# A change to a kernel

A Trainium2 kernel in raw Bass. Each change is traced through the code before it is run; then its result is given, and at the end why.

## The inputs

The reference program's inputs, by name, type and shape:

~~~text
x: float32 [2, 1024, 256]
ctx_1024: float32 [2, 77, 256]
mask_Bx1xS2_bk0: bool [2, 1, 77]
mask_BxSxS2_ik0: int32 [2, 1024, 77]
g_xattn: float32 [2]
g_ffn: float32 [2]
L0_xattn_W_out: float32 [256, 256]
L0_xattn_scale: float32 []
L0_xattn_log_C: float32 []
L0_ffn_router_w: float32 [8, 256]
L0_ffn_w1: float32 [256, 3072]
L0_ffn_w2: float32 [3072, 256]
L1_xattn_W_kv: float32 [256, 512]
L1_xattn_b_kv: float32 [512]
L1_xattn_W_q: float32 [256, 256]
L1_xattn_b_q: float32 [256]
L1_xattn_W_o: float32 [256, 256]
L1_xattn_b_o: float32 [256]
L1_ffn_U1: float32 [256, 64]
L1_ffn_V1: float32 [64, 1024]
L1_ffn_b1: float32 [1024]
L1_ffn_U2: float32 [1024, 64]
L1_ffn_V2: float32 [64, 256]
L1_ffn_b2: float32 [256]
~~~

## The kernel

This version passes the check below. Parts that the changes do not touch are left out, as marked.

~~~python
# ... lines 1 to 4 stand in the diff
F32R = mybir.dt.float32r
BF16 = mybir.dt.bfloat16
I32 = mybir.dt.int32
U8 = mybir.dt.uint8
ALU = mybir.AluOpType
ACT = mybir.ActivationFunctionType
AX = mybir.AxisListType
P = 128
B, S, E = 2, 1024, 256
H, DH = 16, 16
KEYS = 77
G = 2
HG = H // G
PAIRS = HG // 2
KM = P // 2
KL = KEYS - KM
RL = KL * HG
NC = PAIRS + 1
ROWS = KEYS * HG
T = 512
NT = T // P
NB = S // T
BL = B * NB
KE = E // P
WIDTHS = [256] * 4 + [512] * 4
NX = len(WIDTHS)
# ... lines 31 to 35 left out
RANK = 64
# ... lines 37 to 39 left out
EPS = 1e-5
CG = G * NC
SC, DEN, TURN, OUT, PRJ = (0, 1), (2, 3), 4, (5, 6), (7, 3)
# ... lines 43 to 55 stand in the diff
    return (1, 2, 0)[n % 3] if part == LAST else (1, 2, 0, 3)[n % 4]
def output_banks(part, n):
    return (5, 6) if n % 2 == 0 else (7, 3) if part == LAST or (part == FIRST and n < 5) else (4, 7)
# ... lines 59 to 62 left out
def flamingo(nc, x, ctx_rows, ctx_t, mask0, mask1, gates, logc, scale0, w_out_t, router_t, w1, w2, wk, wv, bk, bv,
             wq, bq, wo, bo, u1, v1, b1, u2, v2, b2, consts, out):
    stack = ExitStack()
    with stack:
        def sb(name, shape, dt=F32):
            return stack.enter_context(nc.sbuf_tensor(name, shape, dt))
        def sem(name):
# ... lines 70 to 76 stand in the diff
        minus_half, eps_sb = sb("minus_half", [P, NT]), sb("eps_sb", [P, NT])
        unit_raw = sb("unit_raw", [P, 2, KE + UC, UW])
        unit_h, unit_l = sb("unit_h", [P, 2, KE + UC, UW], F32R), sb("unit_l", [P, 2, KE + UC, UW], F32R)
        rt_raw, rth, rtl = sb("rt_raw", [P, KE, NX]), sb("rth", [P, KE, NX], F32R), sb("rtl", [P, KE, NX], F32R)
        w_out_sb, wo_sb = sb("w_out_sb", [P, KE, E]), sb("wo_sb", [P, KE, E])
        wqh, wql = sb("wqh", [P, KE, E], F32R), sb("wql", [P, KE, E], F32R)
# ... lines 83 to 94 stand in the diff
        ebias = sb("ebias", [P, B, 2])
        mbias = sb("mbias", [P, BL * NT, KEYS], BF16)
        mbT = sb("mbT", [KEYS, B * S], BF16)
        kdh, kdl = sb("kdh", [P, B, G, ROWS], F32R), sb("kdl", [P, B, G, ROWS], F32R)
        vd = sb("vd", [P, 2 * B, 2, E])
        xs = sb("xs", [P, BL * NT, E])
# ... lines 101 to 105 left out
        pr, gl = work[:], work[:, 0:4, :]
        ur, hf = work[:, 0:4, :], work[:, 4:8, :]
        wide = unit_raw[:].rearrange("p s k n -> p (s k n)")
        mask1_sb = wide[:, 0:BL * NT * KEYS].bitcast(I32).rearrange("p (t n) -> p t n", n=KEYS)
        wq_raw = wide[:, 3 * T:4 * T].rearrange("p (k n) -> p k n", k=KE)
        wide = xs[:, 2 * NT:, :].rearrange("p t n -> p (t n)")
        minus_raw, key_raw = wide[0:32, 0:G * ROWS], wide[0:KEYS, G * ROWS:(G + 1) * ROWS]
        v1_raw = work[:, 8:10, :].rearrange("p a n -> p (a n)")
# ... lines 114 to 120 stand in the diff
        hh, hl = (split[:, n].rearrange("p a g n -> p (a g) n") for n in range(2))
        ph, pl = split[:, 0, :, 0], split[:, 1, :, 0]
        mx, mxl, mxs = sb("mx", [P, NT, H]), sb("mxl", [P, NT, H]), sb("mxs", [P, NT, 2, H])
# ... lines 124 to 129 stand in the diff
        def tile_of(banks, t):
            return bank[:, banks[t // 2], (t % 2) * E:(t % 2 + 1) * E]
        gates_loaded, gates_ready = sem("gates_loaded"), sem("gates_ready")
        consts_loaded, context_loaded, weights_loaded = sem("consts_loaded"), sem("context_loaded"), sem("weights_loaded")
        vd_loaded, mask1_loaded = sem("vd_loaded"), sem("mask1_loaded")
        x_loaded = [sem(f"x_loaded{i}") for i in range(BL)]
        cleared, ready, pool_ready = sem("cleared"), sem("ready"), sem("pool_ready")
        keys_split, keys_act = sem("keys_split"), sem("keys_act")
        kd_ready, vd_ready = [sem(f"kd_ready{l}") for l in range(2 * B)], sem("vd_ready")
        carried, carried_pool, chain = sem("carried"), sem("carried_pool"), sem("chain")
        kv_done, kv_copied = sem("kv_done"), sem("kv_copied")
        unit_loaded = [sem("unit_loaded0"), sem("unit_loaded1")]
        unit_high, unit_low = sem("unit_high"), sem("unit_low")
        stat, aggr, vare, rstd_done, xn_done = sem("stat"), sem("aggr"), sem("vare"), sem("rstd_done"), sem("xn_done")
        turned, turned_high, turned_low = sem("turned"), sem("turned_high"), sem("turned_low")
        scored = [sem("scored0"), sem("scored1")]
# ... lines 146 to 151 stand in the diff
        added = [sem("added0"), sem("added1")]
        routed, logits, logits_turned = sem("routed"), sem("logits"), sem("logits_turned")
        odds, comb_ready = sem("odds"), sem("comb_ready")
        hidden, rectified, squared = sem("hidden"), sem("rectified"), sem("squared")
        high, low, down, mixed = sem("high"), sem("low"), sem("down"), sem("mixed")
        q_done, q_high, q_low = sem("q_done"), sem("q_high"), sem("q_low")
        rowscores, rowmax, rowrest, restmax = sem("rowscores"), sem("rowmax"), sem("rowrest"), sem("restmax")
        split_max, max_turned, max_ready = sem("split_max"), sem("max_turned"), sem("max_ready")
        biased = sem("biased")
        low1, low1_high, low1_low = sem("low1"), sem("low1_high"), sem("low1_low")
        inner, gelu_done, low2, low2_copied = sem("inner"), sem("gelu_done"), sem("low2"), sem("low2_copied")
        ffn_done, res_done = sem("ffn_done"), sem("res_done")
        stored = sem("stored")
# ... lines 165 to 197 left out
        def spread_keys(engine, b, l):
            for g in range(G):
                for dst, src in ((kdh, kh), (kdl, kl)):
# ... lines 201 to 206 left out
                    ins = engine.tensor_tensor(dst[:, b, g, PAIRS * P:ROWS].rearrange("p (k h) -> p k h", h=HG),
# ... lines 208 to 211 left out
        def _(sp):
            xv = x.rearrange("b (t p) e -> p (b t) e", p=P)
            ov = out.rearrange("b (t p) e -> p (b t) e", p=P)
            def load_x(i):
                sp.dma_start(xs[:, i * NT:(i + 1) * NT, :], xv[:, i * NT:(i + 1) * NT, :]).then_inc(x_loaded[i], 16)
            load_x(0)
            sp.dma_start(cst[:], consts[:, 0:C_MINUS]).then_inc(consts_loaded, 16)
            for b in range(B):
                sp.dma_start(cT[:, b], ctx_t[b].rearrange("(k p) n -> p k n", p=P)).then_inc(context_loaded, 16)
            sp.dma_start(gate_raw[:], gates.partition_broadcast(P)).then_inc(gates_loaded, 16)
            sp.dma_start(cap[:, 0:1], logc.partition_broadcast(P)).then_inc(gates_loaded, 16)
            sp.dma_start(scale_raw[:], scale0.partition_broadcast(P)).then_inc(gates_loaded, 16)
            sp.wait_ge(cleared, 2)
            for b in range(B):
                for part, (k0, n, heads) in enumerate(((0, KM, 2), (KM, KL, HG))):
                    src = mask0[b, k0:k0 + n].unsqueeze(1).unsqueeze(1).to_broadcast([n, heads, 1])
                    sp.dma_start(mask0_sb[0:n * heads, b, part:part + 1], src).then_inc(context_loaded, 16)
                    src = ctx_rows[b, k0:k0 + n, :].unsqueeze(1).to_broadcast([n, heads, E])
                    sp.dma_start(vd[0:n * heads, b, part, :], src).then_inc(vd_loaded, 16)
            load_x(1)
# ... lines 232 to 238 stand in the diff
            sp.dma_start(rt_raw[:], router_t.rearrange("(k p) n -> p k n", p=P)).then_inc(mask1_loaded, 16)
            sp.dma_start(wq_raw, wq.rearrange("(k p) n -> p k n", p=P)).then_inc(mask1_loaded, 16)
            for half in range(2):
                rs = slice(half * RANK, (half + 1) * RANK)
                sp.dma_start(v1_raw[rs], v1).then_inc(mask1_loaded, 16)
                sp.dma_start(v2_sb[rs, :], v2).then_inc(mask1_loaded, 16)
            for dst, src in ((bq_sb, bq), (b1_sb, b1)):
                sp.dma_start(dst[:], src).then_inc(mask1_loaded, 16)
            for dst, src in ((bo_rows, bo), (b2_rows, b2)):
                sp.dma_start(dst[:], src.partition_broadcast(P)).then_inc(mask1_loaded, 16)
            sp.dma_start(key_raw, consts[0:KEYS, C_KEY:C_END]).then_inc(mask1_loaded, 16)
            for dst, src in ((wo_sb, wo), (u1_sb, u1), (u2_sb, u2)):
                sp.dma_start(dst[:], src.rearrange("(k p) n -> p k n", p=P)).then_inc(mask1_loaded, 16)
            sp.wait_ge(ready, 3)
            load_x(2)
            load_x(3)
            sp.wait_ge(ready, 8)
# ... lines 256 to 272 left out
        def _(pe):
# ... lines 274 to 277 left out
            def turn(s, i, k):
                if (s, i) not in order:
                    return
                pe.wait_ge(xn_done, NT * (norm_at[s, i] + 1))
                n = KE * order[s, i] + k
                if n:
                    pe.wait_ge(turned_low, n)
                if k == 0 and s == 2 and i:
                    pe.wait_ge(*((q_low, G) if i == 1 else (max_ready, i)))
                if k == 0 and s == 3:
                    pe.wait_ge(*((restmax, G * (i + 3) + 1) if i + 3 < BL else (max_ready, BL)))
                for t in range(NT):
                    ins = pe.transpose(bank[:, TURN, t * P:(t + 1) * P],
                                       xn[:, slot[s, i], t, k * P:(k + 1) * P], ident)
                ins.then_inc(turned, 1)
# ... lines 293 to 295 left out
            def scores(a, i, g, c):
                b, r = i // NB, rows_of(c)
                n = CG * i + NC * g + c
                s = bank[0:r, SC[n % 2], :]
                if n >= 2:
                    pe.wait_ge(capped if a == 0 else prob[1], n - 1)
                if a == 1 and i and n % CG == 0:
                    pe.wait_ge(max_ready, i + 1)
                if a == 1 and g == 1 and c < 2 and i + 1 < BL:
                    pe.wait_ge(rowmax, G * NT * (i + 2))
                ks = slice(P * c, P * c + r)
                if a == 0:
                    ins = split3(s, kdh[:, b, g, ks], kdl[:, b, g, ks], xTh[:, i, g, :], xTl[:, i, g, :], True, True)
                else:
                    pe.matmul(s, rows_of_key[:, ks], mbT[:, i * T:(i + 1) * T], start=True, stop=False,
                              skip_group_check=True)
                    split3(s, kdh[:, b, g, ks], kdl[:, b, g, ks], qh[:, i % 2, g, :], ql[:, i % 2, g, :], False, False)
                    ins = pe.matmul(s, minus_head[:, g, ks], mxT[:, i % 2, :], start=False, stop=True,
                                    skip_group_check=True)
                ins.then_inc(scored[a], 1)
            def weigh(a, i, g):
# ... lines 317 to 319 left out
                if i:
                    pe.wait_ge(normed[a], G * (i - 1) + g + 1)
                if i and g:
# ... lines 323 to 342 stand in the diff
                w = w_out_sb if a == 0 else wo_sb
                pe.wait_ge(normed[a], G * (i + 1))
                if i:
                    pe.wait_ge(added[a], NT * i)
                if a == 1:
                    pe.wait_ge(restmax, G * min(i + 3, BL))
                for t in range(NT):
                    for g in range(G):
                        ins = pe.matmul(tile_of(PRJ, t), at[:, g, t * P:(t + 1) * P], w[:, g, :],
                                        start=(g == 0), stop=(g == G - 1))
                    if t % 2:
                        ins.then_inc(projected[a], 1)
            def prepare_keys():
                pe.wait_ge(weights_loaded, 16 * 5)
                for b in range(B):
                    for g in range(G):
                        for k in range(KE):
                            ins = pe.matmul(bank[:, DEN[b], g * 128:g * 128 + KEYS], wk_sb[:, k, g * P:(g + 1) * P],
                                            cT[:, b, k, :], start=(k == 0), stop=(k == KE - 1))
                    ins.then_inc(kv_done, 1)
            def prepare_values(b):
                pe.wait_ge(keys_split, b + 1)
                for part, r in enumerate((P, RL)):
                    for k in range(KE):
                        ins = pe.matmul(bank[0:r, OUT[b], part * E:(part + 1) * E],
# ... lines 368 to 370 left out
            def prepare_mask(b):
                pe.wait_ge(ready, 4)
                pe.wait_ge(kv_copied, 2)
                for t in range(NB * NT):
                    ins = pe.transpose(bank[:, PRJ[b], :].bitcast(BF16)[0:KEYS, t * P:(t + 1) * P],
                                       mbias[:, b * NB * NT + t, :], ident_b[:])
                ins.then_inc(kv_done, 1)
            def attend0():
                for i in range(BL):
# ... lines 380 to 385 left out
                    if i == BL - 1:
                        pe.wait_ge(ready, 9)
                        route(0)
                    scores(0, i, 0, 2)
                    weigh(0, i - 1, 1)
                    if i == 0:
# ... lines 392 to 397 stand in the diff
                    scores(0, i, 1, 0)
                    if i == 0:
                        prepare_values(1)
                    scores(0, i, 1, 1)
                    turn(1, i - 2, 0)
                    scores(0, i, 1, 2)
                    turn(1, i - 2, 1)
                    if i == 0:
                        pe.wait_ge(kv_copied, 4)
                    weigh(0, i, 0)
                    if i == 0:
# ... lines 409 to 414 stand in the diff
                        pe.wait_ge(kv_copied, 6)
            def attend1():
                for i in range(BL):
                    last = i + 1 == BL
                    scores(1, i, 0, 0)
                    scores(1, i, 0, 1)
                    if not last:
                        queries(i + 1, 0)
                    scores(1, i, 0, 2)
                    weigh(1, i - 1, 1)
# ... lines 425 to 430 stand in the diff
                    scores(1, i, 1, 0)
                    turn(3, i - 2, 0)
                    scores(1, i, 1, 1)
                    scores(1, i, 1, 2)
                    turn(3, i - 2, 1)
# ... lines 436 to 443 stand in the diff
            def queries(i, g):
                xT_ready(2, i)
                if g or i:
                    pe.wait_ge(q_low, G * i + g)
                for k in range(KE):
                    gs = slice(g * P, (g + 1) * P)
                    ins = split3(bank[:, TURN, :], wqh[:, k, gs], wql[:, k, gs], xTh[:, i, k, :], xTl[:, i, k, :],
                                 k == 0, k == KE - 1)
                ins.then_inc(q_done, 1)
            def row_scores(i):
# ... lines 454 to 456 left out
                if i == 0:
                    xT_ready(2, 1)
                    pe.wait_ge(mixed, 2 * NT + UNITS * BL * NT)
                for g in range(G):
# ... lines 461 to 474 left out
                    for t in range(NT):
# ... lines 476 to 478 left out
                        ins = pe.matmul(o, qh[:, i % 2, g, t * P:(t + 1) * P], kdh[:, b, g, PAIRS * P:ROWS],
                                        start=False, stop=True)
                    ins.then_inc(rowrest, 1)
            def turn_max(i):
# ... lines 483 to 485 left out
                for t in range(NT):
                    ins = pe.transpose(bank[0:32, TURN, t * P:(t + 1) * P],
                                       mxs[:, t, :, :].rearrange("p a h -> p (a h)"), ident)
                ins.then_inc(max_turned, 1)
            def first_product(part, n):
                pair, c = divmod(n, UC)
                s, i = ORDER[part][pair % len(ORDER[part])]
                for k in range(KE):
                    ws = slice(c * P, (c + 1) * P)
                    ins = split3(bank[:, hidden_bank(part, n), :], unit_h[:, s, k, ws], unit_l[:, s, k, ws],
                                 xTh[:, i, k, :], xTl[:, i, k, :], k == 0, k == KE - 1)
                ins.then_inc(hidden, 1)
            def route(i):
                xT_ready(1, i if i in (0, BL - 1) else BL - 2)
                if i:
                    pe.wait_ge(odds, i)
                for k in range(KE):
                    ins = split3(bank[0:NX, TURN, :], rth[:, k, :], rtl[:, k, :], xTh[:, i, k, :], xTl[:, i, k, :],
                                 k == 0, k == KE - 1)
                ins.then_inc(routed, 1)
                pe.wait_ge(logits, i + 1)
                for t in range(NT):
                    ins = pe.transpose(bank[:, TURN, t * NX:(t + 1) * NX], lg[0:NX, t * P:(t + 1) * P],
                                       ident[0:NX, 0:NX])
                ins.then_inc(logits_turned, 1)
            def expert_step(v, part, step):
# ... lines 512 to 528 left out
                for t in range(NT):
                    ts = slice(t * P, (t + 1) * P)
                    ins = split3(tile_of(output_banks(part, pair), t), hh[:, n, ts], hl[:, n, ts],
# ... lines 532 to 534 left out
            def low_rank_in(i):
# ... lines 536 to 540 left out
                for k in range(KE):
                    xf = (xTh[:, i, k, :], xTl[:, i, k, :])
                    for m, part in enumerate(xf):
                        ins = pe.matmul(bank[k * RANK:(k + 1) * RANK, DEN[0], :], u1_sb[:, k, :], part.bitcast(F32),
                                        start=(m == 0), stop=(m == 1), skip_group_check=True)
                ins.then_inc(low1, 1)
            def low_rank_out(i):
# ... lines 548 to 554 left out
                for t in range(NT):
                    ins = pe.matmul(tile_of(PRJ, t), qq[:, i % 2, t * P:(t + 1) * P], v2_sb[:], start=True, stop=True)
                    if t % 2:
                        ins.then_inc(ffn_done, 1)
            def low_rank(i):
                for n in range(NF + 2):
# ... lines 561 to 570 left out
                    if n >= 3 and n % 2:
                        pe.wait_ge(gelu_done, NF * i + n - 1)
                        for j in (n - 3, n - 2):
                            rs = slice(RANK * (j % 2), RANK * (j % 2) + RANK)
                            ins = pe.matmul(bank[rs, OUT[i % 2], :], u2_sb[:, j, :], gl[:, j % 4, :],
                                            start=(j < 2), stop=(j >= NF - 2), skip_group_check=True)
                        ins.then_inc(low2, 1)
                    if n == 3:
                        low_rank_out(i - 1)
                    if n == 5:
                        low_rank_in(i + 1)
            pe.wait_ge(consts_loaded, 16)
# ... lines 583 to 600 stand in the diff
                expert_step(0, FIRST, step)
                if step == 3:
                    turn(1, BL - 1, 0)
                elif step == 4:
                    turn(1, BL - 1, 1)
# ... lines 606 to 625 left out
            pe.wait_ge(kd_ready[B], 1)
            pe.wait_ge(kd_ready[B + 1], 1)
            row_scores(0)
            turn_max(0)
            pe.wait_ge(max_ready, 1)
            attend1()
# ... lines 632 to 637 stand in the diff
                low_rank(i)
                if i == 0:
                    turn(3, BL - 1, 0)
                    turn(3, BL - 1, 1)
            low_rank_out(BL - 1)
        @block.scalar
        def _(act):
            def turned_high_copy(s, i, k):
                if (s, i) not in order:
                    return
                n = KE * order[s, i] + k
                act.wait_ge(turned, n + 1)
                nc.scalar.activation(xTh[:, i, k, :], bank[:, TURN, :], ACT.Copy).then_inc(turned_high, 1)
            def cap_scores(i, n):
                g, c = divmod(n, NC)
                r = rows_of(c)
                act.wait_ge(scored[0], CG * i + n + 1)
                if CG * i + n >= 2:
                    act.wait_ge(prob[0], CG * i + n - 1)
                nc.scalar.activation(th[0:r, n % 2, :], bank[0:r, SC[n % 2], :], ACT.Tanh,
                                     scale=scale_q[0:r, :]).then_inc(capped, 1)
            def exponent(a, i, n):
# ... lines 660 to 665 left out
                if i:
                    act.wait_ge(weighed[a], G * (i - 1) + g + 1)
                if a == 0:
                    act.wait_ge(capped, CG * i + n + 1)
                    part = c // PAIRS
                    nc.scalar.activation(pr[0:r, n, :], th[0:r, n % 2, :], ACT.Exp, scale=cap[0:r, 1:2],
                                         bias=ebias[0:r, i // NB, part:part + 1]).then_inc(prob[0], 1)
                else:
# ... lines 674 to 679 stand in the diff
                                     bias=bq_sb[:, g:g + 1]).then_inc(q_high, 1)
            def copy_max(i):
                act.wait_ge(max_turned, i + 1)
                nc.scalar.activation(mxT[:, i % 2, :], bank[0:32, TURN, :], ACT.Copy).then_inc(max_ready, 1)
            def route_odds(i):
                act.wait_ge(routed, i + 1)
                nc.scalar.activation(lg[0:NX, :], bank[0:NX, TURN, :], ACT.Copy).then_inc(logits, 1)
                act.wait_ge(logits_turned, i + 1)
                nc.scalar.activation(route_sb[:, 0, i * NT:(i + 1) * NT, :].rearrange("p t e -> p (t e)"),
                                     bank[:, TURN, 0:NT * NX], ACT.Exp, scale=-1.0).then_inc(odds, 1)
            def rectify(part, n, at_step):
                act.wait_ge(hidden, at_step)
                nc.scalar.activation(ur[:, n % 4, :], bank[:, hidden_bank(part, n), :], ACT.Relu).then_inc(rectified, 1)
            def hidden_high(part, n, at_step):
                act.wait_ge(squared, at_step)
                if part != FIRST or n >= 4:
                    act.wait_ge(down, at_step - (2 if part == LAST and STEPS <= n < SPAN else 4))
                nc.scalar.activation(hh[:, hidden_slot(part, n), :], hf[:, n % 4, :], ACT.Copy).then_inc(high, 1)
# ... lines 698 to 702 left out
            def low_rank_high(i):
# ... lines 704 to 706 left out
                nc.scalar.activation(ph[:, i % 2, :], bank[:, DEN[0], :], ACT.Copy).then_inc(low1_high, 1)
# ... lines 708 to 712 left out
            nc.scalar.mul(scale_q[:], scale_raw[:], DH ** -0.5).then_inc(gates_ready, 1)
            turned_high_copy(0, 0, 0)
            turned_high_copy(0, 0, 1)
            act.wait_ge(gates_ready, 4)
            act.wait_ge(chain, 1)
            for i in range(BL):
                for n in range(CG):
                    cap_scores(i, n)
# ... lines 721 to 726 stand in the diff
                        route_odds(0)
# ... lines 728 to 741 stand in the diff
                    turned_high_copy(1, BL - 1, 0)
                elif step == 4:
                    turned_high_copy(1, BL - 1, 1)
# ... lines 745 to 759 left out
            turned_high_copy(2, 1, 0)
            turned_high_copy(2, 1, 1)
            copy_max(0)
            for i in range(BL):
# ... lines 764 to 769 stand in the diff
                        queries_high(i + 1, n - 1)
                    if n == 7 and not last:
                        copy_max(i + 1)
                    if n >= 8:
# ... lines 774 to 781 stand in the diff
                    act.wait_ge(inner, m + 1)
                    if m >= 4:
                        act.wait_ge(low2, (m - 4) // 2 + 1)
# ... lines 785 to 792 left out
        def _(pool):
            def rsqrt(s, i):
# ... lines 795 to 799 left out
                nc.gpsimd.tensor_tensor(veps[:], mv[:, :, 1], eps_sb[:], ALU.add).then_inc(vare, 1)
# ... lines 801 to 854 left out
        def _(dve):
            v = nc.vector
            chained = [0]
            def link(ins):
                chained[0] += 1
                ins.then_inc(chain, 1)
                dve.wait_ge(chain, chained[0])
            def norm(s, i):
# ... lines 863 to 883 left out
                last = [m for m in norms[:n] if slot[m] == slot[s, i]]
                if last:
                    dve.wait_ge(turned, KE * (order[last[-1]] + 1))
                for t in range(NT):
                    v.tensor_scalar(xn[:, slot[s, i], t, :], xs[:, i * NT + t, :], mv[:, t, 0:1], rstd[:, t:t + 1],
                                    ALU.subtract, ALU.mult).then_inc(xn_done, 1)
            def turned_low_part(s, i, k):
                if (s, i) not in order:
                    return
# ... lines 893 to 907 stand in the diff
                if a == 1:
                    dve.wait_ge(biased, bias_at[2, i])
                for t in range(NT):
                    dve.wait_ge(projected[a], NT // 2 * i + t // 2 + 1)
                    row = xs[:, i * NT + t, :]
                    v.scalar_tensor_tensor(out=row, in0=tile_of(PRJ, t), scalar=gate[:, 2 * a:2 * a + 1], in1=row,
                                           op0=ALU.mult, op1=ALU.add).then_inc(added[a], 1)
            def square(part, n, at_step):
                dve.wait_ge(rectified, at_step)
                if part != FIRST or n >= 4:
                    dve.wait_ge(high, at_step - 4)
                    dve.wait_ge(low, at_step - 4)
                v.tensor_tensor(hf[:, n % 4, :], bank[:, hidden_bank(part, n), :], ur[:, n % 4, :],
                                ALU.mult).then_inc(squared, 1)
            def hidden_low(part, n, at_step):
                dve.wait_ge(high, at_step)
                m = hidden_slot(part, n)
                v.tensor_tensor(hl[:, m, :], hf[:, n % 4, :], hh[:, m, :].bitcast(F32), ALU.subtract).then_inc(low, 1)
            def choose(t0, t1):
# ... lines 927 to 930 left out
                m1, k1, m2, k2, den, inv, ginv, _ = (rone[:, i, tiles] for i in range(8))
# ... lines 932 to 980 left out
            def queries_low(i, g):
                dve.wait_ge(q_high, G * i + g + 1)
                v.scalar_tensor_tensor(out=ql[:, i % 2, g, :], in0=bank[:, TURN, :], scalar=bq_sb[:, g:g + 1],
                                       in1=qh[:, i % 2, g, :].bitcast(F32), op0=ALU.add,
                                       op1=ALU.subtract).then_inc(q_low, 1)
# ... lines 986 to 1012 left out
            def result(i):
# ... lines 1014 to 1016 left out
                for t in range(NT):
                    dve.wait_ge(ffn_done, NT // 2 * i + t // 2 + 1)
                    row = xs[:, i * NT + t, :]
                    v.scalar_tensor_tensor(out=row, in0=tile_of(PRJ, t), scalar=gate[:, 3:4], in1=row,
                                           op0=ALU.mult, op1=ALU.add).then_inc(res_done, 1)
            def widen(b):
                link(v.tensor_copy(ctx_wide[:, :, 0:P].rearrange("p k (n h) -> p k n h", h=2),
                                   cT[:, b, :, 0:KM].unsqueeze(3).to_broadcast([P, KE, KM, 2])))
                v.tensor_copy(ctx_wide[:, :, P:P + RL].rearrange("p k (n h) -> p k n h", h=HG),
                              cT[:, b, :, KM:KEYS].unsqueeze(3).to_broadcast([P, KE, KL, HG])).then_inc(keys_split, 1)
            def layer1_context():
# ... lines 1028 to 1031 left out
                v.tensor_scalar(mbias[:], mask1_sb, 0.0, MASKED, ALU.is_equal, ALU.mult).then_inc(ready, 1)
                for b in range(B):
                    dve.wait_ge(kv_done, b + 1)
                    for g in range(G):
                        link(v.tensor_scalar(k1[:, b, g, :], bank[:, DEN[b], g * 128:g * 128 + KEYS],
                                             bk_sb[:, g:g + 1], None, ALU.add))
                    link(v.tensor_copy(kh[:, B + b], k1[:, b]))
                    v.tensor_tensor(kl[:, B + b], k1[:, b], kh[:, B + b].bitcast(F32),
# ... lines 1040 to 1046 stand in the diff
                        widen(b + 1)
                v.tensor_copy(rth[:], rt_raw[:]).then_inc(ready, 1)
                v.tensor_copy(wqh[:], wq_raw).then_inc(ready, 1)
# ... lines 1050 to 1057 left out
            v.memset(vd[:], 0.0).then_inc(cleared, 1)
            norm(0, 0)
            dve.wait_ge(consts_loaded, 16)
            dve.wait_ge(context_loaded, 16 * 3 * B)
            v.tensor_copy(kh[:, 0:B], cT[:]).then_inc(keys_act, 1)
            dve.wait_ge(keys_act, 1)
            v.tensor_tensor(kl[:, 0:B], cT[:], kh[:, 0:B].bitcast(F32), ALU.subtract).then_inc(keys_act, 1)
# ... lines 1065 to 1067 left out
            turned_low_part(0, 0, 1)
            dve.wait_ge(gates_ready, 4)
            link(v.tensor_scalar(ebias[:], mask0_sb[:], REMOVED, cap[:, 2:3], ALU.mult, ALU.add))
            norm(0, 1)
            for i in range(BL):
                turned_low_part(0, i + 1, 0)
# ... lines 1074 to 1086 stand in the diff
                        dve.wait_ge(kv_done, 2 * B + b + 1)
                        v.tensor_copy(mbT[:, b * S:(b + 1) * S],
# ... lines 1089 to 1101 stand in the diff
            choose(0, AT - NT)
            for step in range(SPAN):
                if step:
                    prepare_hidden(0, FIRST, step)
                if step % UC == UC - 1:
                    mix(0, FIRST, step // UC)
# ... lines 1108 to 1120 left out
            for step in range(SPAN):
# ... lines 1122 to 1133 left out
                elif step == 13:
                    queries_low(0, 1)
            turned_low_part(2, 1, 0)
            turned_low_part(2, 1, 1)
            row_max(0)
            norm(2, 2)
            for i in range(BL):
# ... lines 1141 to 1152 stand in the diff
                turned_low_part(2, i + 2, 1)
                norm(3, i - 1)
# ... lines 1155 to 1160 stand in the diff
            norm(3, BL - 1)
            for i in range(BL):
                result(i - 1)
                low_rank_low(i + 1)
                dve.wait_ge(low2, NF // 2 * (i + 1))
                v.tensor_copy(qq[:, i % 2, :], bank[:, OUT[i % 2], :]).then_inc(low2_copied, 1)
# ... lines 1167 to 1170 left out
def kernel(**inputs):
# ... lines 1172 to 1181 left out
    main = row < PAIRS * P
    key_of_row = _np.where(main, row % P // 2, KM + (row - PAIRS * P) // HG)
    head_of_row = _np.where(main, row // P * 2 + row % 2, (row - PAIRS * P) % HG)
    consts = _np.zeros((P, C_END), _np.float32)
    consts[:, C_EYE:C_SAME2] = _np.eye(P)
# ... lines 1187 to 1193 stand in the diff
    consts[0:KEYS, C_KEY:C_END] = _np.arange(KEYS)[:, None] == key_of_row[None, :]
    named = {
        "x": a["x"],
# ... lines 1197 to 1225 left out
    for name, v in named.items():
        v = _np.ascontiguousarray(v)
        arrays[f"in_{name}"] = v
        args.append(nc.dram_tensor(f"in_{name}", v.shape, _mybir.dt.from_np(v.dtype), kind="ExternalInput").ap())
    args.append(nc.dram_tensor("out_0", (B, S, E), F32, kind="ExternalOutput").ap())
# ... lines 1231 to 1233 left out
~~~

## The check

Each version is built for the chip and then run in the instruction-level simulator with its race detector on. The run must end, and the outputs must be finite and agree with the reference within bounds. A version can fail by a data race, a semaphore race, a deadlock, NaN or inf, wrong values, a read of memory that it has not written, or a refusal by the build. The simulator fills memory that was never written with NaN and refuses most reads of bytes that still belong to an earlier tile.

## Change 1, to the kernel above

~~~diff
--- before.py
+++ after.py
@@ -1,4 +1,5 @@
 from contextlib import ExitStack
+import numpy as np
 import concourse.bass as bass
 from concourse import mybir
 F32 = mybir.dt.float32
@@ -43,13 +44,12 @@
 FIRST, MIDDLE, LAST = range(3)
 SPAN = 2 * STEPS
 AHEAD = 3
-ORDER = [[(0, 0), (0, 1), (0, 2), (1, 0), (0, 3), (1, 1), (1, 2), (1, 3)],
+ORDER = [[(0, 0), (0, 1), (1, 0), (0, 2), (0, 3), (1, 1), (1, 2), (1, 3)],
          [(s, i) for s in range(2) for i in range(BL)]]
-ORDER.append(ORDER[FIRST])
+ORDER.append([(0, 0), (0, 1), (0, 2), (1, 0), (0, 3), (1, 1), (1, 2), (1, 3)])
 FREED = UC * (1 + max(n for n, (s, i) in enumerate(ORDER[FIRST]) if s == 0))
-C_EYE, C_SAME2, C_SAME8, C_HEAD, C_RANK, C_MINUS, C_KEY, C_END = (
-    0, P, P + 32, 2 * P + 32, 2 * P + 32 + HG, 2 * P + 32 + 2 * HG, 2 * P + 32 + 2 * HG + G * ROWS,
-    2 * P + 32 + 2 * HG + (G + 1) * ROWS)
+C_EYE, C_SAME2, C_SAME8, C_HEAD, C_RANK, C_SUM2, C_SUM8, C_SPREAD, C_MINUS, C_KEY, C_END = (
+    int(n) for n in np.cumsum([0, P, 32, P, HG, HG, 32 + HG - 2, 32, T, G * ROWS, ROWS]))
 def hidden_bank(part, n):
     if part == FIRST and n < SPAN:
         return n % 3
@@ -70,7 +70,8 @@
             return stack.enter_context(nc.semaphore(name))
         cst = sb("cst", [P, C_MINUS])
         ident, same2, same8 = cst[:, 0:P], cst[:, C_SAME2:C_SAME8], cst[:, C_SAME8:C_HEAD]
-        head_of_feature, rank_of_expert = cst[:, C_HEAD:C_RANK], cst[:, C_RANK:C_MINUS]
+        head_of_feature, rank_of_expert = cst[:, C_HEAD:C_RANK], cst[:, C_RANK:C_SUM2]
+        sum2, sum8, spread_head = cst[:, C_SUM2:C_SUM8], cst[:, C_SUM8:C_SPREAD], cst[:, C_SPREAD:C_MINUS]
         minus_head = sb("minus_head", [32, G, ROWS], F32R)
         rows_of_key = sb("rows_of_key", [KEYS, ROWS], BF16)
         ident_b = sb("ident_b", [P, P], BF16)
@@ -83,12 +84,11 @@
         u1_sb, u2_sb, v2_sb = sb("u1_sb", [P, KE, RANK]), sb("u2_sb", [P, NF, RANK]), sb("v2_sb", [P, E])
         v1h, v1l = sb("v1h", [P, NF * P], F32R), sb("v1l", [P, NF * P], F32R)
         bk_sb, bq_sb, b1_sb = sb("bk_sb", [P, G]), sb("bq_sb", [P, G]), sb("b1_sb", [P, NF])
-        bv_rows, bo_rows, b2_rows = sb("bv_rows", [P, E]), sb("bo_rows", [P, E]), sb("b2_rows", [P, E])
+        bo_rows, b2_rows = sb("bo_rows", [P, E]), sb("b2_rows", [P, E])
         gate_raw, gate = sb("gate_raw", [P, 4]), sb("gate", [P, 4])
         cap, scale_raw, scale_q = sb("cap", [P, 3]), sb("scale_raw", [P, 1]), sb("scale_q", [P, 1])
         cT = sb("cT", [P, B, KE, KEYS])
         kh, kl = sb("kh", [P, 2 * B, G, KEYS], F32R), sb("kl", [P, 2 * B, G, KEYS], F32R)
-        k1 = sb("k1", [P, B, G, KEYS])
         ctx_wide_flat = sb("ctx_wide", [P, T])
         ctx_wide = ctx_wide_flat[:, 0:KE * (P + RL)].rearrange("p (k n) -> p k n", k=KE)
         mask0_sb = sb("mask0_sb", [P, B, 2], U8)
@@ -114,7 +114,7 @@
         th = sb("th", [P, 2, T])
         qq = th
         lg = ctx_wide_flat
-        at = sb("at", [P, G, T])
+        at, inv_sb = sb("at", [P, G, T]), sb("inv_sb", [P, P])
         wk_sb, wv_sb = (xn[:, 1, g * KE:(g + 1) * KE, :] for g in range(G))
         split = sb("split", [P, 2, 2, G, T], F32R)
         qh, ql = split[:, 0], split[:, 1]
@@ -124,6 +124,9 @@
         mxT = sb("mxT", [32, 2, T], F32R)
         AT = BL * NT
         route_sb = sb("route_sb", [P, 6, AT, NX])
+        early = route_sb[:].rearrange("p a t n -> p (a t n)")
+        bv_rows = early[:, 0:E]
+        k1 = early[:, E:E + B * G * KEYS].rearrange("p (b g n) -> p b g n", b=B, g=G)
         rone = sb("rone", [P, 8, AT])
         comb, comb_now = sb("comb", [P, UNITS, AT]), sb("comb_now", [P, 2, AT])
         bank = stack.enter_context(nc.psum_tensor("bank", [P, 8, 512], F32))
@@ -146,6 +149,8 @@
         capped = sem("capped")
         prob = [sem("prob0"), sem("prob1")]
         weighed = [sem("weighed0"), sem("weighed1")]
+        spreaded = [sem("spreaded0"), sem("spreaded1")]
+        weighed_copied = [sem("weighed_copied0"), sem("weighed_copied1")]
         inverse = [sem("inverse0"), sem("inverse1")]
         normed = [sem("normed0"), sem("normed1")]
         projected = [sem("projected0"), sem("projected1")]
@@ -232,7 +237,7 @@
             for dst, src in ((wk_sb, wk), (wv_sb, wv)):
                 sp.dma_start(dst, src.rearrange("(k p) n -> p k n", p=P)).then_inc(weights_loaded, 16)
             sp.dma_start(bk_sb[:], bk).then_inc(weights_loaded, 16)
-            sp.dma_start(bv_rows[:], bv.partition_broadcast(P)).then_inc(weights_loaded, 16)
+            sp.dma_start(bv_rows, bv.partition_broadcast(P)).then_inc(weights_loaded, 16)
             sp.dma_start(w_out_sb[:], w_out_t.rearrange("(k p) n -> p k n", p=P)).then_inc(weights_loaded, 16)
             sp.dma_start(mask1_sb, mask1.rearrange("b (t p) n -> p (b t) n", p=P)).then_inc(mask1_loaded, 16)
             sp.dma_start(minus_raw, consts[0:32, C_MINUS:C_KEY]).then_inc(mask1_loaded, 16)
@@ -323,20 +328,31 @@
                     pe.wait_ge(added[a], NT * i)
                 if (i, g) == (0, 0):
                     pe.wait_ge(vd_ready, 4 * (a + 1))
-                for v in (True, False):
-                    o = bank[:, (OUT if v else DEN)[g], :]
-                    if v:
-                        pe.wait_ge(prob[a], CG * i + NC * g + PAIRS)
-                    for c in range(PAIRS):
-                        ps = slice(32 * c, 32 * c + 32)
-                        w = vd[:, B * a + b, 0, g * P + 32 * c:g * P + 32 * c + 32] if v else same2
-                        pe.matmul(o[ps], w, pr[:, NC * g + c, :], start=True, stop=False, skip_group_check=True)
+                pe.wait_ge(prob[a], CG * i + NC * g + PAIRS)
+                for c in range(PAIRS):
+                    ps = slice(32 * c, 32 * c + 32)
+                    pe.matmul(bank[ps, OUT[g], :], vd[:, B * a + b, 0, g * P + 32 * c:g * P + 32 * c + 32],
+                              pr[:, NC * g + c, :], start=True, stop=False, skip_group_check=True)
+                for c in range(PAIRS):
+                    for t in range(NT):
+                        pe.matmul(bank[32 * t:32 * t + 32, DEN[g], 0:P], sum2[:, HG - 2 - 2 * c:HG - 2 - 2 * c + 32],
+                                  pr[:, NC * g + c, t * P:(t + 1) * P], start=(c == 0), stop=False,
+                                  skip_group_check=True)
                 pe.wait_ge(prob[a], CG * i + NC * (g + 1))
-                for v in (True, False):
-                    w = vd[0:RL, B * a + b, 1, g * P:(g + 1) * P] if v else same8[0:RL]
-                    ins = pe.matmul(bank[:, (OUT if v else DEN)[g], :], w, pr[0:RL, NC * g + PAIRS, :],
-                                    start=False, stop=True, skip_group_check=True)
-                ins.then_inc(weighed[a], 1)
+                for t in range(NT):
+                    pe.matmul(bank[32 * t:32 * t + 32, DEN[g], 0:P], sum8[0:RL],
+                              pr[0:RL, NC * g + PAIRS, t * P:(t + 1) * P], start=False, stop=True,
+                              skip_group_check=True)
+                pe.matmul(bank[:, OUT[g], :], vd[0:RL, B * a + b, 1, g * P:(g + 1) * P], pr[0:RL, NC * g + PAIRS, :],
+                          start=False, stop=True, skip_group_check=True).then_inc(weighed[a], 1)
+            def spread(a, i, g):
+                if i < 0:
+                    return
+                pe.wait_ge(inverse[a], G * i + g + 1)
+                for t in range(NT):
+                    ins = pe.matmul(bank[:, DEN[g], t * P:(t + 1) * P], spread_head[:, t * P:(t + 1) * P], inv_sb[:],
+                                    start=True, stop=True)
+                ins.then_inc(spreaded[a], 1)
             def project(a, i):
                 if i < 0:
                     return
@@ -392,6 +408,7 @@
                         prepare_keys()
                     scores(0, i, 0, 3)
                     turn(0, i + 1, 1)
+                    spread(0, i - 1, 1)
                     scores(0, i, 0, 4)
                     if i == 0:
                         prepare_values(0)
@@ -409,6 +426,7 @@
                         for b in range(B):
                             prepare_mask(b)
                     scores(0, i, 1, 3)
+                    spread(0, i, 0)
                     project(0, i - 1)
                     scores(0, i, 1, 4)
                     if i == 0:
@@ -425,6 +443,7 @@
                     if not last:
                         queries(i + 1, 1)
                     scores(1, i, 0, 3)
+                    spread(1, i - 1, 1)
                     scores(1, i, 0, 4)
                     if not last:
                         row_scores(i + 1)
@@ -436,8 +455,9 @@
                     weigh(1, i, 0)
                     if not last:
                         turn_max(i + 1)
+                    scores(1, i, 1, 3)
+                    spread(1, i, 0)
                     project(1, i - 1)
-                    scores(1, i, 1, 3)
                     turn(2, i + 2, 0)
                     scores(1, i, 1, 4)
                     turn(2, i + 2, 1)
@@ -583,18 +603,19 @@
             turn(0, 0, 0)
             turn(0, 0, 1)
             attend0()
-            turn(1, BL - 2, 0)
             pe.wait_ge(unit_low, 1)
             pe.wait_ge(prob[0], CG * BL - 1)
             first_product(FIRST, 0)
-            turn(1, BL - 2, 1)
             weigh(0, BL - 1, 1)
-            route(1)
             first_product(FIRST, 1)
-            route(2)
+            spread(0, BL - 1, 1)
             pe.wait_ge(normed[0], G * BL - 1)
             first_product(FIRST, 2)
             project(0, BL - 1)
+            turn(1, BL - 2, 0)
+            turn(1, BL - 2, 1)
+            route(1)
+            route(2)
             for step in range(SPAN):
                 if step == UC:
                     pe.wait_ge(added[0], NT * BL)
@@ -632,6 +653,7 @@
             turn(3, BL - 2, 0)
             turn(3, BL - 2, 1)
             weigh(1, BL - 1, 1)
+            spread(1, BL - 1, 1)
             low_rank_in(0)
             project(1, BL - 1)
             for i in range(BL):
@@ -674,6 +696,13 @@
                     act.wait_ge(scored[1], CG * i + n + 1)
                     nc.scalar.activation(pr[0:r, n, :], bank[0:r, SC[n % 2], :], ACT.Exp,
                                          scale=DH ** -0.5).then_inc(prob[1], 1)
+            def copy_weighed(a, i, g):
+                if i < 0:
+                    return
+                act.wait_ge(weighed[a], G * i + g + 1)
+                if i:
+                    act.wait_ge(projected[a], NT // 2 * i)
+                nc.scalar.activation(at[:, g, :], bank[:, OUT[g], :], ACT.Copy).then_inc(weighed_copied[a], 1)
             def queries_high(i, g):
                 act.wait_ge(q_done, G * i + g + 1)
                 nc.scalar.activation(qh[:, i % 2, g, :], bank[:, TURN, :], ACT.Identity,
@@ -721,6 +750,10 @@
                     if (i, n) == (0, 9):
                         act.wait_ge(ready, 10)
                     exponent(0, i, n - 1)
+                    if n == 3:
+                        copy_weighed(0, i - 1, 1)
+                    if n == 8:
+                        copy_weighed(0, i, 0)
                     if n in (2, 4):
                         turned_high_copy(0, i + 1, n // 2 - 1)
                     if (i, n) == (BL - 1, 1):
@@ -728,14 +761,15 @@
                     if n in (7, 8):
                         turned_high_copy(1, i - 2, n - 7)
             exponent(0, BL - 1, CG - 1)
-            turned_high_copy(1, BL - 2, 0)
             act.wait_ge(weighed[0], G * BL - 1)
             rectify(FIRST, 0, 1)
+            copy_weighed(0, BL - 1, 1)
+            rectify(FIRST, 1, 2)
+            hidden_high(FIRST, 0, 1)
+            turned_high_copy(1, BL - 2, 0)
             turned_high_copy(1, BL - 2, 1)
             route_odds(1)
-            rectify(FIRST, 1, 2)
             route_odds(2)
-            hidden_high(FIRST, 0, 1)
             for step in range(SPAN):
                 expert_step(0, FIRST, step)
                 if step == 3:
@@ -764,6 +798,10 @@
                 last = i + 1 == BL
                 for n in range(CG):
                     exponent(1, i, n)
+                    if n == 3:
+                        copy_weighed(1, i - 1, 1)
+                    if n == 8:
+                        copy_weighed(1, i, 0)
                     if n in (5, 6):
                         turned_high_copy(3, i - 2, n - 5)
                     if n in (1, 2) and not last:
@@ -774,8 +812,8 @@
                         turned_high_copy(2, i + 2, n - 8)
             turned_high_copy(3, BL - 2, 0)
             turned_high_copy(3, BL - 2, 1)
+            copy_weighed(1, BL - 1, 1)
             low_rank_high(0)
-            act.wait_ge(weighed[1], G * BL)
             for i in range(BL):
                 for n in range(NF):
                     m = NF * i + n
@@ -893,15 +931,19 @@
                 dve.wait_ge(turned_high, KE * order[s, i] + k + 1)
                 v.tensor_tensor(xTl[:, i, k, :], bank[:, TURN, :], xTh[:, i, k, :].bitcast(F32),
                                 ALU.subtract).then_inc(turned_low, 1)
+            def invert(a, i, g):
+                if i < 0:
+                    return
+                dve.wait_ge(weighed[a], G * i + g + 1)
+                if a or i or g:
+                    dve.wait_ge(*((spreaded[a], G * i + g) if i or g else (spreaded[0], G * BL)))
+                v.reciprocal(inv_sb[:], bank[:, DEN[g], 0:P]).then_inc(inverse[a], 1)
             def normalise(a, i, g):
                 if i < 0:
                     return
-                dve.wait_ge(weighed[a], G * i + g + 1)
-                if i:
-                    dve.wait_ge(projected[a], NT // 2 * i)
-                v.reciprocal(at[:, g, :], bank[:, DEN[g], :]).then_inc(inverse[a], 1)
-                dve.wait_ge(inverse[a], G * i + g + 1)
-                v.tensor_tensor(at[:, g, :], bank[:, OUT[g], :], at[:, g, :], ALU.mult).then_inc(normed[a], 1)
+                dve.wait_ge(spreaded[a], G * i + g + 1)
+                dve.wait_ge(weighed_copied[a], G * i + g + 1)
+                v.tensor_tensor(at[:, g, :], at[:, g, :], bank[:, DEN[g], :], ALU.mult).then_inc(normed[a], 1)
             def add(a, i):
                 if i < 0:
                     return
@@ -1040,7 +1082,7 @@
                                     ALU.subtract).then_inc(kv_copied, 1)
                 for b in range(B):
                     dve.wait_ge(kv_done, B + b + 1)
-                    link(v.tensor_tensor(vd[:, B + b, 0, :], bank[:, OUT[b], 0:E], bv_rows[:], ALU.add))
+                    link(v.tensor_tensor(vd[:, B + b, 0, :], bank[:, OUT[b], 0:E], bv_rows, ALU.add))
                     v.tensor_tensor(vd[0:RL, B + b, 1, :], bank[0:RL, OUT[b], E:2 * E], bv_rows[0:RL],
                                     ALU.add).then_inc(kv_copied, 1)
                     if b + 1 < B:
@@ -1074,13 +1116,15 @@
                 if i == 0:
                     dve.wait_ge(weights_loaded, 16 * 5)
                     widen(0)
+                invert(0, i - 1, 1)
+                turned_low_part(0, i + 1, 1)
                 normalise(0, i - 1, 1)
-                turned_low_part(0, i + 1, 1)
                 if i == 0:
                     layer1_context()
                 norm(0, i + 2)
                 turned_low_part(1, i - 2, 0)
                 turned_low_part(1, i - 2, 1)
+                invert(0, i, 0)
                 normalise(0, i, 0)
                 if i == 0:
                     for b in range(B):
@@ -1089,13 +1133,14 @@
                                       bank[0:KEYS, PRJ[b], :].bitcast(BF16)).then_inc(kv_copied, 1)
                 add(0, i - 1)
                 norm(1, i - 1)
+            invert(0, BL - 1, 1)
+            square(FIRST, 0, 1)
+            normalise(0, BL - 1, 1)
+            dve.sem_inc(mixed, 2 * NT)
+            square(FIRST, 1, 2)
+            hidden_low(FIRST, 0, 1)
             turned_low_part(1, BL - 2, 0)
             turned_low_part(1, BL - 2, 1)
-            normalise(0, BL - 1, 1)
-            dve.sem_inc(mixed, 2 * NT)
-            square(FIRST, 0, 1)
-            square(FIRST, 1, 2)
-            hidden_low(FIRST, 0, 1)
             prepare_hidden(0, FIRST, 0)
             add(0, BL - 1)
             norm(1, BL - 1)
@@ -1141,12 +1186,15 @@
                 last = i + 1 == BL
                 if not last:
                     queries_low(i + 1, 0)
+                invert(1, i - 1, 1)
+                if not last:
+                    queries_low(i + 1, 1)
                 normalise(1, i - 1, 1)
                 if not last:
-                    queries_low(i + 1, 1)
                     row_max(i + 1)
                 turned_low_part(3, i - 2, 0)
                 turned_low_part(3, i - 2, 1)
+                invert(1, i, 0)
                 normalise(1, i, 0)
                 turned_low_part(2, i + 2, 0)
                 add(1, i - 1)
@@ -1155,6 +1203,7 @@
                 norm(2, i + 3)
             turned_low_part(3, BL - 2, 0)
             turned_low_part(3, BL - 2, 1)
+            invert(1, BL - 1, 1)
             normalise(1, BL - 1, 1)
             low_rank_low(0)
             add(1, BL - 1)
@@ -1187,7 +1236,11 @@
     consts[:, C_SAME2:C_SAME8] = (r[:, None] % 2) == (_np.arange(32)[None, :] // DH)
     consts[:, C_SAME8:C_HEAD] = (r[:, None] % HG) == (r[None, :] // DH)
     consts[:, C_HEAD:C_RANK] = (r[:, None] // DH) == _np.arange(HG)[None, :]
-    consts[:, C_RANK:C_MINUS] = NX - _np.arange(NX)
+    consts[:, C_RANK:C_SUM2] = NX - _np.arange(NX)
+    consts[:, C_SUM2:C_SUM8] = (_np.arange(32 + HG - 2)[None, :] + 2 - r[:, None] % 2) % HG == 0
+    consts[:, C_SUM8:C_SPREAD] = (_np.arange(32)[None, :] % HG) == (r[:, None] % HG)
+    for t in range(NT):
+        consts[:, C_SPREAD + t * P:C_SPREAD + (t + 1) * P] = r[:, None] == 32 * t + r[None, :] // DH
     for g in range(G):
         consts[0:32, C_MINUS + g * ROWS:C_MINUS + (g + 1) * ROWS] = \
             -((_np.arange(32)[:, None] % H) == (g * HG + head_of_row[None, :])).astype(_np.float32)
~~~

### Trace

1. Hunks, in order.
- Constants: `ORDER[FIRST]` reordered, LAST keeps the old list; `C_SUM2`, `C_SUM8`, `C_SPREAD` added, offsets from `np.cumsum`.
- `cst` views `sum2`, `sum8`, `spread_head`; `bv_rows` and `k1` lose their own tensors and alias `route_sb`; `inv_sb` [P, P] added.
- Semaphores `spreaded[2]`, `weighed_copied[2]`.
- SP: the `bv_rows` destination is now a view.
- PE: `weigh` writes compact sums to `DEN[g]` columns 0:128; new `spread`; calls placed in `attend0`, `attend1` and the tail; `turn(1, BL-2)`, `route(1)`, `route(2)` moved after `project(0, BL-1)`.
- ACT: new `copy_weighed` from `OUT[g]` to `at`, called at n == 3 and n == 8; tail reordered.
- DVE: `invert` split from `normalise`; both replaced in the loops; tail reordered.
- Host: values of the new constants.

2. Constant widths. Widths 128, 32, 128, 8, 8, 38, 32, 512, 1232, 616: the third is written `P`, the two after it are `HG`. `C_HEAD..C_RANK` and `C_RANK..C_SUM2` are 8 wide each, matching NX = 8. `sum2` is 32+HG-2 = 38 wide; slices start at 6-2c, so c = 0 takes 6:38 and c = 3 takes 0:32. In bounds.

3. Is the arithmetic right? `sum2` column j is 1 where (j+2-r%2)%8 == 0. With j = m+6-2c this gives m%8 == 2c + r%2, the local head of row r in pair c. `sum8` gives m%8 == r%8. So row 32t+m of `DEN[g]` holds head m%8's sum for query tile t. `spread_head` picks row 32t + m//16 for feature m, head 0..7. Every one of the 128 rows is filled, so the reciprocal meets no unwritten row. The values are right.

4. Accumulation bits. Each quadrant t of `DEN[g]` gets start=True at c == 0 only. The Trainium skill's PSUM page says that first matmul clears the bank over the written quadrants, so the four t groups are independent. In `spread`, four start=True matmuls fill disjoint columns once each; clearing bits leaves data. Closed.

5. Aliases. `early` needs 256 + 2·2·77 = 564 floats of 6·16·8 = 768. `bv_rows` is written under `weights_loaded` and read by DVE in `layer1_context` at i = 0. The first printed write of `route_sb` is `route_odds(0)` at (i, n) = (BL-1, 1), which lies behind many DVE handoffs such as `turned_low`. `k1` is written and read by DVE, with `link` between. Closed.

6. SBUF growth: cst +582 floats, `inv_sb` +128, minus 256 and 308: +146 floats, 584 bytes. Small.

7. `inv_sb` reuse: `invert` waits `spreaded[a]` ≥ G*i+g, the previous spread; the first of layer 1 waits `spreaded[0]` ≥ 8. `spread` waits `inverse[a]` ≥ G*i+g+1. Ordered both ways.

8. `OUT[g]` and `DEN[g]`: the next `weigh` waits `normed[a]` ≥ G*(i-1)+g+1, and `normalise` itself waits `weighed_copied` and `spreaded`. Bank 2 is reused by `first_product(FIRST, 2)` after `normed[0]` ≥ G*BL-1 = 7, which covers the last DEN[0] read. Bank 3 is PRJ's second bank: `project(0, i-1)` waits `normed` ≥ G*i. No conflict.

9. Now liveness of layer 0, since `copy_weighed` adds a wait to ACT: `if i: act.wait_ge(projected[a], NT // 2 * i)`. `project` increments at t = 1 and 3, two per call, so `copy_weighed(0, i, 0)` needs `project(0, i-1)`. Where is that issued? In PE iteration i: `scores(0, i, 1, 3)`, `spread(0, i, 0)`, `project(0, i - 1)`. So the ACT copy at n == 8 also waits behind `spread(0, i, 0)`, which waits `inverse[0]` ≥ 2i+1.

10. i = 0: no projected wait. PE has issued `weigh(0,0,0)` before score 8, so ACT's copy proceeds; DVE's `invert(0,0,0)` follows `weighed`; `spread` follows. Progress. i = 1: ACT waits `projected[0]` ≥ 2; PE needs `inverse[0]` ≥ 3; on DVE, `turned_low_part(1, -1, ...)` returns at the `order` guard, so `invert(0,1,0)` runs once `weighed[0]` ≥ 3. `spread(0,1,0)` and `project(0,0)` follow. Progress.

11. i = 2, where (1, i-2) is the real pair (1, 0). ACT at n = 8, in program order: `cap_scores(2, 8)`, `exponent(0, 2, 7)`, `if n == 8: copy_weighed(0, i, 0)`, and only then `if n in (7, 8): turned_high_copy(1, i - 2, n - 7)`, the k = 1 copy of (1, 0).
- ACT stands at `projected[0]` ≥ 4, which needs `project(0, 1)`.
- PE has passed `turn(1, 0, 1)`, `weigh(0, 2, 0)` and score 8, and stands in `spread(0, 2, 0)` at `inverse[0]` ≥ 5; `project(0, 1)` is after it.
- DVE order is `turned_low_part(1, i - 2, 0)`, `turned_low_part(1, i - 2, 1)`, `invert(0, i, 0)`. The k = 1 part waits `turned_high` ≥ KE*order[1,0]+2.

12. Could that `turned_high` count be met otherwise? Only `turned_high_copy` raises it in the printed lines. Before this point ACT has made (0,0) to (0,3) twice each, 8 increments, and (1,0) k = 0 at n = 7, making 9. With `order[1,0]` = 4, the order in which the calls come, DVE needs 10, and the tenth is the ACT copy queued behind `copy_weighed(0, 2, 0)`. The definition of `order` is left out, but PE, ACT and DVE all index by it and its counts must match this call sequence.

13. Could (1, 0) be absent from `order`? Then `turn(1, i - 2, ...)` would do nothing for i = 2, yet blocks 0 and 1 of norm 1 have no other printed turn call: the explicit calls are for BL-2 and BL-1 only. ORDER uses both blocks, 0 and 1. So the pair is present, and the circle is ACT → PE → DVE → ACT. Each engine's stream waits in order, so none passes its wait.

14. Did the wait exist before without a circle? Earlier `normalise` on DVE carried the `projected` wait, and neither ACT nor a PE `spread` stood in between: `project(0, i-1)` needed only `normed[0]` ≥ G*i. ACT went on to the k = 1 copy. The new ACT wait and the new PE wait close the loop.

15. Layer 1 for comparison: ACT's n == 8 copy comes after `turned_high_copy(3, i-2, ...)` at n = 5, 6, and the (2, i+2) low parts come after `invert(1, i, 0)` on DVE. No such circle. The moved tail puts `turned_high_copy(1, BL-2, ...)` after `copy_weighed(0, BL-1, 1)`, with PE and DVE in matching order; no circle there.

16. Weighing: arithmetic, buffers and bank reuse hold. At layer 0, i = 2, the wait circle is independent of timing and reached before any output is stored. The forecast is a deadlock: ACT at `projected[0]` ≥ 4, PE at `inverse[0]` ≥ 5, DVE at `turned_high` for (1, 0), k = 1.

Verdict before the run: it deadlocks (chance of passing: 4 in 100).

### Result

The version deadlocked.

~~~text
DeadlockException: Deadlock detected!
simulate(): machine quiescent with 24 timeline(s) still parked — deadlock:
  Core 0: DVE waits for ACT, ACT waits for PE, PE waits for DVE.
  The program has branches, so an instruction said to be still to come may never run.
  Core 0: DVE is stuck at I-4329 (TensorTensor, kernel.py:932): turned_high (Sem136) is 9 and must be >= 10. ACT I-3237 (Activation, kernel.py:672) would add 1, but comes 1 instruction after I-3235, where ACT is stuck; 22 more instructions would add to it.
  Core 0: ACT is stuck at I-3235 (Activation, kernel.py:705): projected0 (Sem153) is 2 and must be >= 4. PE I-552 (Matmult, kernel.py:367) would add 1, but comes 8 instructions after I-543, where PE is stuc
~~~

## Trying a fix

Step 11 found this circle. DVE's missing tenth `turned_high` is the k = 1 copy behind `copy_weighed(0, 2, 0)`, where ACT has 2 of 4 on `projected0`; PE's own line is cut off. Issuing that copy first breaks the circle and keeps the `projected` guard on `at`.

~~~diff
--- before.py
+++ after.py
@@ -753,6 +753,4 @@
                     if n == 3:
                         copy_weighed(0, i - 1, 1)
-                    if n == 8:
-                        copy_weighed(0, i, 0)
                     if n in (2, 4):
                         turned_high_copy(0, i + 1, n // 2 - 1)
@@ -761,4 +759,6 @@
                     if n in (7, 8):
                         turned_high_copy(1, i - 2, n - 7)
+                    if n == 8:
+                        copy_weighed(0, i, 0)
             exponent(0, BL - 1, CG - 1)
             act.wait_ge(weighed[0], G * BL - 1)
~~~

ACT makes `turned_high` 10 before it needs `projected[0]`; DVE can then reach `invert(0, 2, 0)`, PE `spread` and `project(0, 1)`, and ACT its copy. PE's `turn(1, 0, 1)` stands before `weigh(0, 2, 0)`, so the moved call adds no reverse dependence, and i = 3 follows the same order. Counts and space stay unchanged. The risk is a fault in the reordered tail or layer 1 that the early deadlock hid, perhaps a bank race resting on left-out waits. Chance of passing: 80 in 100.

The patched version passed the check.

The run confirms the cause and that the moved call ends this deadlock; the layer-1 and tail order, unpatched, held in the same run, which was not on a chip. The patch cures the fault. It gives up only the place of the n == 8 copy ahead of `turned_high_copy(1, i - 2, 1)`. Layer 1 needs no such move: `turn(2, i + 2, 0)` follows `project(1, i - 1)` on PE.

## Why change 1 failed

The deciding rule comes from the code: each engine's stream executes its waits in program order, so an increment that stands behind a wait must not be needed by the work that would satisfy that wait.

Before the change, `normalise(0, i, 0)` held the `projected` wait on DVE, behind both low parts of (1, i - 2), and no printed ACT line waited for `project`.

A chip would hang too: the Trainium skill's page on debugging hangs lists unsatisfiable semaphore waits as a cause.

The trace in hindsight. The forecast before the run was right; steps 9, 11 and 12 decided it and hold.

Step 14 is false in "needed only `normed[0]` ≥ G*i": `project(0, 1)` also waits `added[0]` ≥ 4, by `pe.wait_ge(added[a], NT * i)`. That count comes from `add(0, 0)` in DVE's iteration 1, so the conclusion stands.

Steps 12 and 13 leaned on the left-out definition of `order`; the reported counts settle it for the pair (1, 0). The failing version never reached most of what step 15 cleared. The patched version ran through layer 1 and the tail with those lines unchanged and bears it out.

To carry over. When a wait moves to another engine, list what that engine issues after it, and check that the awaited increment does not sit behind a wait, new or old, that needs one of those later instructions, directly or through another engine. Trace the first loop trip on which guarded calls such as `turned_high_copy(1, i - 2, ...)` become real.
